# Per-expert W1/W2 sum of squares moved from the scalar engine to tensor-engine Gram matmuls, with a diagonal reduction on the vector engine

A Trainium2 kernel in raw Bass, reviewed for correctness before it was run.

## The reference

~~~python
import numpy as np
import jax
import jax.numpy as jnp
def _softmax(x, axis=-1):
    return jax.nn.softmax(x, axis=axis)
def _gelu(x):
    return jax.nn.gelu(x, approximate=True)
def _silu(x):
    return jax.nn.silu(x)
def _sigmoid(x):
    return jax.nn.sigmoid(x)
def _layernorm(x, axis=-1, eps=1e-05):
    m = jnp.mean(x, axis=axis, keepdims=True)
    v = jnp.var(x, axis=axis, keepdims=True)
    return (x - m) / jnp.sqrt(v + eps)
def _scatter_add(tgt, idx, src, axis=0):
    return tgt.at[idx].add(src)
def _segment_sum(src, seg, n):
    return jax.ops.segment_sum(src, seg, n)
kernel_name = 'mk_xattn_ffn_d1_seqx_r4_f4103c'
def setup_inputs(seed: int=0):
    np.random.seed(seed)
    _w = jnp.asarray
    def _rec_inputs():
        import jax
        import jax.numpy as jnp
        _rk = jax.random.key(seed)
        x = -7.109e-05 + 0.9999 * jax.random.normal(jax.random.fold_in(_rk, 1), (4, 512, 512), jnp.float32)
        _lenS = 512 - jax.random.randint(jax.random.fold_in(_rk, 7), (4,), 0, max(1, 512 // 4) + 1, jnp.int32)
        _lenS2 = 512 - jax.random.randint(jax.random.fold_in(_rk, 8), (4,), 0, max(1, 512 // 4) + 1, jnp.int32)
        _ctx_512P = jax.random.normal(jax.random.fold_in(_rk, 11), (4, 16, 128), jnp.float32)
        _ctx_512c = jax.random.dirichlet(jax.random.fold_in(_rk, 511), 0.3 * jnp.ones((16,), jnp.float32), (4, 512))
        _ctx_512t = jnp.einsum('bsk,bkd->bsd', _ctx_512c, _ctx_512P)
        _ctx_512t = _ctx_512t * jax.lax.rsqrt(jnp.mean(jnp.square(_ctx_512t)) + 1e-12) * 0.953939
        ctx_512 = 2.81802e-05 + 1.00001 * (_ctx_512t + 0.3 * jax.random.normal(jax.random.fold_in(_rk, 611), (4, 512, 128), jnp.float32))
        return (x, ctx_512)
    x, ctx_512 = _rec_inputs()
    def _L0_xattn_setup():
        import jax, jax.numpy as jnp
        import numpy as np
        EPS = 1e-06
        IMAGE_DIMS = 512
        key = jax.random.key(seed)
        k1, k2, k3 = jax.random.split(key, 3)
        B, I, J, D = (16, 512, 512, 128)
        p = jax.random.normal(k1, (B, I, J), dtype=jnp.float32)
        k_v = jax.random.normal(k2, (B, J, D), dtype=jnp.float32)
        W_k = jax.random.normal(k3, (D, D), dtype=jnp.float32) * (1.0 / np.sqrt(D))
        b_k = jnp.zeros((D,), dtype=jnp.float32)
        ln_gamma = jnp.ones((J,), dtype=jnp.float32)
        ln_beta = jnp.zeros((J,), dtype=jnp.float32)
        return {'p': p, 'k_v': k_v, 'W_k': W_k, 'b_k': b_k, 'ln_gamma': ln_gamma, 'ln_beta': ln_beta}
    _L0_xattn_all = _L0_xattn_setup()
    _L0_xattn_in = {k: v for k, v in _L0_xattn_all.items() if k in ('W_k', 'b_k', 'ln_gamma', 'ln_beta')}
    del _L0_xattn_all
    def _L0_ffn_setup():
        import jax, jax.numpy as jnp
        import numpy as np
        TOP_K = 2
        key = jax.random.key(seed)
        ks = jax.random.split(key, 5)
        B, T, D, E, H = (4, 512, 512, 8, 352)
        s = 1.0 / np.sqrt(D)
        sh = 1.0 / np.sqrt(H)
        return {'x': jax.random.normal(ks[0], (B, T, D), dtype=jnp.float32), 'Wg': jax.random.normal(ks[1], (E, D), dtype=jnp.float32) * s, 'W1': jax.random.normal(ks[2], (E, H, D), dtype=jnp.float32) * s, 'W2': jax.random.normal(ks[3], (E, H, D), dtype=jnp.float32) * s, 'W3': jax.random.normal(ks[4], (E, D, H), dtype=jnp.float32) * sh}
    _L0_ffn_all = _L0_ffn_setup()
    _L0_ffn_in = {k: v for k, v in _L0_ffn_all.items() if k in ('Wg', 'W1', 'W2', 'W3')}
    del _L0_ffn_all
    return {'x': x, 'ctx_512': ctx_512, 'L0_xattn_W_k': _L0_xattn_in['W_k'], 'L0_xattn_b_k': _L0_xattn_in['b_k'], 'L0_xattn_ln_gamma': _L0_xattn_in['ln_gamma'], 'L0_xattn_ln_beta': _L0_xattn_in['ln_beta'], 'L0_ffn_Wg': _L0_ffn_in['Wg'], 'L0_ffn_W1': _L0_ffn_in['W1'], 'L0_ffn_W2': _L0_ffn_in['W2'], 'L0_ffn_W3': _L0_ffn_in['W3']}
def reference(x, ctx_512, L0_xattn_W_k, L0_xattn_b_k, L0_xattn_ln_gamma, L0_xattn_ln_beta, L0_ffn_Wg, L0_ffn_W1, L0_ffn_W2, L0_ffn_W3):
    import jax
    import jax.numpy as jnp
    def _L0_xattn_ref(p, k_v, W_k, b_k, ln_gamma, ln_beta):
        import jax, jax.numpy as jnp
        import numpy as np
        EPS = 1e-06
        IMAGE_DIMS = 512
        kv = k_v @ W_k.T + b_k
        out = jnp.einsum('bij,bjd->bid', p, kv)
        scale = IMAGE_DIMS ** (-0.5)
        sim = jnp.einsum('bid,bjd->bij', out, kv) * scale
        mu = jnp.mean(sim, axis=-1, keepdims=True)
        var = jnp.var(sim, axis=-1, keepdims=True)
        sim = (sim - mu) * jax.lax.rsqrt(var + EPS) * ln_gamma + ln_beta
        attn = jax.nn.softmax(sim, axis=-1)
        return attn
    def _L0_ffn_ref(x, Wg, W1, W2, W3):
        import jax, jax.numpy as jnp
        import numpy as np
        TOP_K = 2
        E = Wg.shape[0]
        scores = jnp.einsum('btd,ed->bte', x, Wg)
        topk_s, topk_i = jax.lax.top_k(scores, TOP_K)
        probs = jax.nn.softmax(topk_s, axis=-1)
        onehot = (topk_i[..., None] == jnp.arange(E)).astype(x.dtype)
        w = jnp.einsum('btk,btke->bte', probs, onehot)
        y = jnp.zeros_like(x)
        for e in range(E):
            h = jax.nn.silu(jnp.einsum('btd,hd->bth', x, W1[e])) * jnp.einsum('btd,hd->bth', x, W2[e])
            y = y + w[..., e:e + 1] * jnp.einsum('bth,dh->btd', h, W3[e])
        return y
    x = x + _L0_xattn_ref(_layernorm(x, axis=-1), ctx_512, L0_xattn_W_k, L0_xattn_b_k, L0_xattn_ln_gamma, L0_xattn_ln_beta)
    x = x + _L0_ffn_ref(_layernorm(x, axis=-1), L0_ffn_Wg, L0_ffn_W1, L0_ffn_W2, L0_ffn_W3)
    return x
_drawn_inputs = setup_inputs
def setup_inputs(seed=0):
    import zlib
    import numpy as np
    out = dict(_drawn_inputs(seed))
    spreads = {'L0_xattn_b_k': (0.0, 2.0),
     'L0_xattn_ln_gamma': (1.0, 0.6),
     'L0_xattn_ln_beta': (0.0, 2.0)}
    factors = {'ctx_512': 2.93, 'L0_xattn_W_k': 5.095}
    for name, (base, spread) in spreads.items():
        noise = np.random.default_rng([zlib.crc32(name.encode()), seed]).standard_normal(out[name].shape)
        drawn = base * np.exp(spread * noise) if base else spread * noise
        out[name] = jnp.asarray(drawn.astype(out[name].dtype))
    for name, factor in factors.items():
        out[name] = (out[name] * factor).astype(out[name].dtype)
    return out
~~~

## The kernel before

This version passed the check below.

Parts that the change does not touch are left out, as marked.

~~~python
from contextlib import ExitStack
import numpy as np
import concourse.bass as bass
from concourse import mybir
ALU = mybir.AluOpType
ACT = mybir.ActivationFunctionType
F32, F16, BF16, I32, U32 = mybir.dt.float32, mybir.dt.float16, mybir.dt.bfloat16, mybir.dt.int32, mybir.dt.uint32
AX = mybir.AxisListType
P = 128
B, N, D = 4, 512, 512
C = 128
E, H = 8, 352
T = B * N
TPB = N // P
G = T // P
DC = D // P
HCH = [(0, 128), (128, 128), (256, 96)]
HC = len(HCH)
TOPK = 2
NT = (TOPK * T + E * (P - 1)) // P
NQ = NT + 1
ROW = D + 4
XEPS, SEPS = 1e-5, 1e-6
NTHR = T // P
W12N, W3N = DC * 2 * H, HC * D
WH = W12N // 2
RING = 4
WARM_GATHER = 28
NSCALE = 2.0 ** 10
WSCALE = 2.0 ** 15
# ... lines 31 to 34 left out
def build(nc, x, xT, ctxT, wkT, bk, gamma, beta, wgT, w12, w3, out):
    ctx = ExitStack()
    with ctx:
        def sb(name, shape, dt=F32):
            return ctx.enter_context(nc.sbuf_tensor(name, shape, dt))
        def sem(name):
            return ctx.enter_context(nc.semaphore(name))
        bank = [ctx.enter_context(nc.psum_tensor(f"bank{i}", [P, 512], F32)) for i in range(8)]
        n_table = nc.dram_tensor("n_table", [T, ROW], F32, kind="Internal").ap()
        Wp = sb("Wp", [P, E * 2 * W12N], F16)
        W3 = sb("W3", [P, E * W3N])
        wst = [W3[:, k * W12N:(k + 1) * W12N] for k in range(RING)]
        stage = sb("stage", [P, 2 * W12N])
        w3p = [stage[:, o:o + W3N].bitcast(F16) for o in (2 * W12N - W3N, DC * N)]
        xT_s = stage[:, 0:DC * N]
        ctx_s = stage[:, DC * N:DC * N + T]
        wjunk = stage[:, DC * N + T:DC * N + T + WH // 2].bitcast(BF16)
        wk_s = sb("wk_s", [P, C])
        bk_s = sb("bk_s", [P, 1])
        wg_s = sb("wg_s", [P, DC, E])
        gam_s = sb("gam_s", [P, N])
        beta_s = sb("beta_s", [P, N])
        x_s = sb("x_s", [P, TPB, D])
        kv_s = sb("kv_s", [P, N])
        kvg_s = sb("kvg_s", [P, N])
        kvj_s = sb("kvj_s", [P, TPB, C])
        G_s = sb("G_s", [P, C])
        oT_s = sb("oT_s", [P, N])
        prod_s = sb("prod_s", [P, N])
        L_s = sb("L_s", [P, 2, N])
        x1_s = sb("x1_s", [P, 2, D])
        n_s = sb("n_s", [P, 2, D])
        nT_s = sb("nT_s", [P, 2, D])
        junk = sb("junk", [P, D])
        ident = sb("ident", [P, P])
        below = sb("below", [P, P], F16)
        ones16 = sb("ones16", [P, P], F16)
        iota = sb("iota", [P, P])
        thr = sb("thr", [P, NTHR])
        tok1 = sb("tok1", [P, G])
        dump1 = sb("dump1", [P, 1])
        half = sb("half", [P, 1])
        inv_d = sb("inv_d", [P, 1])
        eps_x = sb("eps_x", [P, 1])
        spare_v = sb("spare_v", [1, 16])
        spare_a = sb("spare_a", [P, 2])
        spare_p = sb("spare_p", [1, 16])
        ones = sb("ones", [P, P])
        guard = sb("guard", [P, E])
        wsq = sb("wsq", [P, 2, 2])
        wsum = sb("wsum", [P, 2])
        wrs = sb("wrs", [P, 2])
        wrec = sb("wrec", [P, 2])
        wscale = sb("wscale", [P, E])
        winv = sb("winv", [P, E])
        winvh = sb("winvh", [P, E])
        w3sq = sb("w3sq", [P, E])
        w3sum = sb("w3sum", [P, E])
        w3rs = sb("w3rs", [P, E])
        w3sc = sb("w3sc", [P, E])
        w3rec = sb("w3rec", [P, E])
        yinv = sb("yinv", [P, E])
        zero8 = sb("zero8", [P, E])
        ksum = sb("ksum", [P, 1])
        kneg = sb("kneg", [P, 1])
# ... lines 100 to 150 left out
        hid = [x1_s[:, k, 0:H] for k in range(2)]
        hT = [n_s[:, k, 0:HC * P].bitcast(F16).rearrange("p (k c m) -> p k (c m)", k=2, m=P) for k in range(2)]
        ym = [oT_s[:, :], kvj_s[:, :, :].rearrange("p a n -> p (a n)")]
        wm = sb("wm", [P, 2])
        wsel = sb("wsel", [P, 2])
        wmul = sb("wmul", [P, 2])
        s_const = sem("s_const")
        s_key = sem("s_key")
        s_gam = sem("s_gam")
        s_cin = sem("s_cin")
        s_zst = sem("s_zst")
        s_xT = sem("s_xT")
        s_xl = [sem(f"s_xl{i}") for i in range(TPB)]
        s_w = [sem(f"s_wl{i}") for i in range(RING)]
        s_w3 = [sem(f"s_w3_{i}") for i in range(E)]
        s_wq, s_wqp, s_wsum, s_wmax, s_wrs, s_wsc, s_wrec, s_winv = [
            sem(n) for n in ("s_wq", "s_wqp", "s_wsum", "s_wmax", "s_wrs", "s_wsc", "s_wrec", "s_winv")]
        s_hi, s_lo = sem("s_hi"), sem("s_lo")
        s_w3q, s_w3qp, s_w3s, s_w3r, s_w3sc, s_w3rec, s_yinv, s_yt = [
            sem(n) for n in ("s_w3q", "s_w3qp", "s_w3s", "s_w3r", "s_w3sc", "s_w3rec", "s_yinv", "s_yt")]
        s_w3h, s_w3l = sem("s_w3h"), sem("s_w3l")
        s_stx = [sem(f"s_stx{i}") for i in range(2)]
        s_stn = [sem(f"s_stn{i}") for i in range(2)]
        s_wst = sem("s_wst")
        s_zr = sem("s_zr")
        s_ngam = sem("s_ngam")
        s_kvp, s_kv, s_kneg, s_kvc, s_kvjp, s_kvj = [sem(n) for n in ("s_kvp", "s_kv", "s_kneg", "s_kvc", "s_kvjp", "s_kvj")]
        s_Gp, s_G, s_op, s_o, s_ogp, s_prod, s_mp, s_msq, s_kvg = [
            sem(n) for n in ("s_Gp", "s_G", "s_op", "s_o", "s_ogp", "s_prod", "s_mp", "s_msq", "s_kvg")]
        s_dl, s_ed, s_wd, s_w1, s_w2, s_wi = [sem(n) for n in ("s_dl", "s_ed", "s_wd", "s_w1", "s_w2", "s_wi")]
        s_bn, s_mv, s_va, s_al, s_S, s_T, s_L, s_E, s_ei, s_x1 = [
            sem(n) for n in ("s_bn", "s_mv", "s_va", "s_al", "s_S", "s_T", "s_L", "s_E", "s_ei", "s_x1")]
# ... lines 183 to 192 left out
        NCONST = 15
# ... lines 194 to 222 left out
        FIRST, PAIRS = 3, (NT - 2 - 3) // 2
# ... lines 224 to 237 left out
        def _(eng):
# ... lines 239 to 250 left out
            def load_w12(e):
                wait(eng, s_lo, 2 * (e - RING) + 2)
                eng.dma_start(wst[e % RING], w12[e]).then_inc(s_w[e % RING], 16)
            def load_w3(e):
                first = min(E - 1, RING + (e * W3N + W3N - 1) // W12N)
# ... lines 256 to 299 left out
        def _(eng):
            eng.memset(ident[:, :], 0.0).then_inc(s_const, 1)
            eng.memset(below[:, :], 1.0).then_inc(s_const, 1)
            eng.memset(ones[:, :], 1.0).then_inc(s_const, 1)
            eng.memset(half[:, :], -0.5).then_inc(s_const, 1)
            eng.memset(inv_d[:, :], 1.0 / D).then_inc(s_const, 1)
            eng.memset(eps_x[:, :], XEPS).then_inc(s_const, 1)
            eng.memset(guard[:, :], 1e-30).then_inc(s_const, 1)
            eng.wait_ge(s_const, 7)
            eng.affine_select(out=ident[:, :], in_=ident[:, :], compare_op=ALU.not_equal, fill=1.0, base=0,
                              pattern=[[-1, P]], channel_multiplier=1).then_inc(s_const, 1)
            eng.affine_select(out=below[:, :], in_=below[:, :], compare_op=ALU.is_gt, fill=0.0, base=0,
                              pattern=[[1, P]], channel_multiplier=-1).then_inc(s_const, 1)
            eng.memset(ones16[:, :], 1.0).then_inc(s_const, 1)
            eng.memset(zero8[:, :], 0.0).then_inc(s_const, 1)
            for dst, step, n, first, mul in ((iota, 1, P, 0, 0), (thr, P, NTHR, 0, 0), (tok1, P, G, 1, 1), (dump1, 0, 1, T + 1, 1)):
                eng.iota(dst[:, :], [[step, n]], base=first, channel_multiplier=mul,
                         allow_small_or_imprecise_dtypes=True).then_inc(s_const, 1)
            def scale(b, i):
                g, k = g_of(b, i), i % 2
# ... lines 320 to 322 left out
            def norm(b, i):
                g, k = g_of(b, i), i % 2
                eng.wait_ge(s_sq, g + 1)
                eng.tensor_tensor(vd[:, k:k + 1], ssq[:, k:k + 1], inv_d[:, :], ALU.mult).then_inc(s_vd, 1)
                eng.wait_ge(s_vd, g + 1)
                eng.tensor_tensor(vr[:, k:k + 1], vd[:, k:k + 1], eps_x[:, :], ALU.add).then_inc(s_vr, 1)
                eng.wait_ge(s_vr, g + 1)
                wait(eng, s_n, g - 1)
                eng.tensor_tensor(rstd[:, k:k + 1], vr[:, k:k + 1], half[:, :], ALU.pow).then_inc(s_rs, 1)
                hold(eng, 0, (s_rs, g + 1), (s_stn[k], 16 * (b * TPB // 2 + i // 2)), (s_nTp, g - 1))
                eng.tensor_scalar(n_s[:, k, :], x1_s[:, k, :], xneg[:, k:k + 1], rstd[:, k:k + 1], ALU.add, ALU.mult).then_inc(s_n, 1)
            def gamma_keys(b):
                eng.wait_ge(s_kvc, b + 1)
                wait(eng, s_ngam, 2)
                wait(eng, s_S, TPB * b)
                eng.tensor_tensor(kvg_s[:, :], kv_s[:, :], gam_s[:, :], ALU.mult).then_inc(s_kvg, 1)
            def slot(b, i):
                bn_, in_ = lead(b, i)
# ... lines 341 to 343 left out
                if n % 2 == 1 and 0 <= (n - 1) // 2 < E:
                    k = (n - 1) // 2
                    eng.wait_ge(s_wmax, k + 1)
                    wait(eng, s_winv, 2 * (k - 1))
                    eng.tensor_tensor(wrs[:, k % 2:k % 2 + 1], wsum[:, k % 2:k % 2 + 1], half[:, :], ALU.pow).then_inc(s_wrs, 1)
                b1, i1 = lag(b, i, 1)
                if real(b1):
# ... lines 351 to 357 left out
            eng.wait_ge(s_ohq, 1)
            eng.wait_ge(s_const, NCONST)
            eng.tensor_tensor(oh_q.rearrange("p (g k) q -> p g (k q)", k=TOPK), oh_q.rearrange("p (g k) q -> p g (k q)", k=TOPK),
                              tok1[:, :, None].to_broadcast([P, G, TOPK * NQ]), ALU.mult).then_inc(s_rq, 1)
            eng.wait_ge(s_idx, 1)
            for i in range(2):
# ... lines 364 to 378 left out
            def body(j, r):
                gather(j + 1, r)
                t = 2 * j + r - 1
                if exists(t):
                    eng.tensor_copy(scol[:, 1 - r:2 - r], sidx[:, bass.ds(t, 1)]).then_inc(s_scc, 1)
                    hold(eng, 2, (s_scc, t + 1), (s_y, t + 1), (s_sct, 16 * t))
                    eng.indirect_dma_start(out=out, out_offset=bass.IndirectOffsetOnAxis(ap=scol[:, 1 - r:2 - r], axis=0),
                                           in_=ym[1 - r], in_offset=None, compute_op=ALU.add).then_inc(s_sct, 16)
            gather(0, 0)
            gather(0, 1)
            eng.wait_ge(s_w3s, 1)
            eng.tensor_tensor(w3rs[:, :], w3sum[:, :], half[:, 0:1].to_broadcast([P, E]), ALU.pow).then_inc(s_w3r, 1)
            eng.wait_ge(s_idx, 2)
            expert_tiles(eng, body)
        @block.scalar
        def _(eng):
            eng.wait_ge(s_const, 4)
            eng.activation(spare_a[:, 0:1], half[:, :], ACT.Exp)
            def kv_evac(b):
                eng.wait_ge(s_kvp, b + 1)
                wait(eng, s_kvg, b)
                wait(eng, s_kneg, b)
                eng.activation(kv_s[:, :], bank[0][:, :], ACT.Identity, bias=bk_s[:, 0:1], accum_out=ksum[:, 0:1]).then_inc(s_kv, 1)
            def kvj_evac(b):
                eng.wait_ge(s_kvjp, b + 1)
# ... lines 404 to 416 left out
            def slot(b, i):
# ... lines 418 to 423 left out
                if real(b):
# ... lines 425 to 427 left out
                    eng.activation(L_s[:, k, :], L_s[:, k, :], ACT.Exp, scale=-1.0, bias=lmin[:, k:k + 1],
                                   accum_out=esum[:, k:k + 1]).then_inc(s_E, 1)
                bn_, in_ = lead(b, i)
                if real(bn_):
                    scaled(bn_, in_)
                b1, i1 = lag(b, i, 1)
                if real(b1):
                    g, k = g_of(b1, i1), i1 % 2
                    eng.wait_ge(s_xn, g + 1)
                    wait(eng, s_vd, g - 1)
                    wait(eng, s_sq, g)
                    eng.activation(junk[:, :], x1_s[:, k, :], ACT.Square, bias=xneg[:, k:k + 1],
                                   accum_out=ssq[:, k:k + 1]).then_inc(s_sq, 1)
                if i == 2 and real(b + 1):
                    o_evac(b + 1)
                if i == 3 and real(b + 2):
                    kv_evac(b + 2)
                if i == 0 and real(b + 1):
                    kvj_evac(b + 1)
                if real(b3) and i3 == 3:
                    eng.wait_ge(s_dl, b3 + 1)
                    cols = bass.ds(b3 * TPB, TPB)
                    eng.activation(edl[:, cols], dlt[:, cols], ACT.Exp).then_inc(s_ed, 1)
            def squares(k, h):
                eng.wait_ge(s_w[k % RING], 16 * (k // RING + 1))
                wait(eng, s_wqp, k - 1)
                wait(eng, s_wq, 2 * k + h)
                eng.activation(wjunk, wst[k % RING][:, h * WH:(h + 1) * WH], ACT.Square,
                               accum_out=wsq[:, k % 2, h:h + 1]).then_inc(s_wq, 1)
            def weights(n):
                if n // 2 + 1 < E:
                    squares(n // 2 + 1, n % 2)
                k, h = n // 2 - 1, n % 2
                if 0 <= k < E:
                    eng.wait_ge(s_wsc, k + 1)
                    eng.activation(Wp[:, 2 * k * W12N + h * WH:2 * k * W12N + (h + 1) * WH], wst[k % RING][:, h * WH:(h + 1) * WH],
                                   ACT.Copy, scale=wscale[:, k:k + 1]).then_inc(s_hi, 1)
            eng.wait_ge(s_key, 16 * 3)
            kv_evac(0)
            kvj_evac(0)
            o_evac(0)
            squares(0, 0)
            squares(0, 1)
            batches(slot, None, weights)
            for e in range(E):
                eng.wait_ge(s_w3[e], 16)
                wait(eng, s_w3q, e)
                eng.activation(w3junk, W3[:, e * W3N:(e + 1) * W3N], ACT.Square, accum_out=w3sq[:, e:e + 1]).then_inc(s_w3q, 1)
            eng.activation(spare_a[:, 1:2], half[:, :], ACT.Silu)
            def mT_evac(j, r):
                t = 2 * j + r
                if exists(t):
                    eng.wait_ge(s_mTp, t + 1)
                    wait(eng, s_bp, t - 1)
                    eng.activation(nTm[r][:, 0:D], bank[5][:, :], ACT.Copy, scale=NSCALE).then_inc(s_mT, 1)
            def w3_high(t, r, e, c):
                if not exists(t):
                    return
# ... lines 486 to 512 left out
            eng.wait_ge(s_tab, 1)
            eng.wait_ge(s_winv, 2 * E)
            mT_evac(0, 0)
            mT_evac(0, 1)
# ... lines 517 to 519 left out
        def _(eng):
            def centre_keys(b):
                eng.wait_ge(s_kv, b + 1)
                eng.tensor_scalar(kneg[:, :], ksum[:, :], -1.0 / N, None, ALU.mult).then_inc(s_kneg, 1)
                eng.wait_ge(s_kneg, b + 1)
                eng.tensor_scalar(kv_s[:, :], kv_s[:, :], kneg[:, 0:1], None, ALU.add).then_inc(s_kvc, 1)
            def gram_copy(b):
                eng.wait_ge(s_Gp, b + 1)
                wait(eng, s_ogp, b)
                eng.tensor_scalar(G_s[:, :], bank[0][:, 0:C], 1.0 / N, None, ALU.mult).then_inc(s_G, 1)
            def square_in(b):
                eng.wait_ge(s_ogp, b + 1)
                eng.wait_ge(s_o, b + 1)
                wait(eng, s_mp, b)
                eng.tensor_tensor(prod_s[:, :], bank[0][:, :], oT_s[:, :], ALU.mult).then_inc(s_prod, 1)
            def mean_square(b):
                eng.wait_ge(s_mp, b + 1)
                eng.tensor_scalar(msq[:, :], bank[1][:, 0:TPB], N * SEPS * XEPS, None, ALU.add).then_inc(s_msq, 1)
            def x_stats(b, i):
                g, k = g_of(b, i), i % 2
# ... lines 540 to 543 left out
            def scale_in(b, i):
# ... lines 545 to 547 left out
                wait(eng, s_al, g - 1)
                eng.tensor_scalar(va[:, k:k + 1], mv[:, k, 1:2], N * SEPS, msq[:, i:i + 1], ALU.mult, ALU.add).then_inc(s_va, 1)
            def router(b):
                cols = bass.ds(b * TPB, TPB)
                eng.wait_ge(s_ti, TPB * (b + 1) + 1)
                eng.tensor_tensor(dlt[:, cols], top[:, :, 1],
                                  top[:, :, 0], ALU.subtract).then_inc(s_dl, 1)
                eng.tensor_copy(wrow[:, cols, 2:4], topi[:, :, 0:2]).then_inc(s_wi, 1)
            def router_weights(b):
                cols = bass.ds(b * TPB, TPB)
                eng.wait_ge(s_ed, b + 1)
                eng.tensor_scalar(wden[:, cols], edl[:, cols], 1.0, None, ALU.add).then_inc(s_wd, 1)
                eng.wait_ge(s_wd, b + 1)
                w1 = wrow[:, cols, 0:1].rearrange("p g a -> p (g a)")
                w2 = wrow[:, cols, 1:2].rearrange("p g a -> p (g a)")
                eng.reciprocal(w1, wden[:, cols]).then_inc(s_w1, 1)
                eng.wait_ge(s_w1, b + 1)
                eng.tensor_tensor(w2, edl[:, cols], w1, ALU.mult).then_inc(s_w2, 1)
            def weight_sums(k):
                eng.wait_ge(s_wqp, k + 1)
                wait(eng, s_wrs, k - 1)
                cols = slice(k % 2, k % 2 + 1)
                eng.tensor_reduce(wsum[:, cols], bank[7][:, E:E + 2], AX.X, ALU.add).then_inc(s_wsum, 1)
                eng.wait_ge(s_wsum, k + 1)
                eng.tensor_tensor(wsum[:, cols], wsum[:, cols], guard[:, 0:1], ALU.max).then_inc(s_wmax, 1)
            def weight_scale(k):
                eng.wait_ge(s_wrs, k + 1)
                r = wrs[:, k % 2:k % 2 + 1]
                eng.tensor_scalar(wscale[:, k:k + 1], r, WSCALE, None, ALU.mult).then_inc(s_wsc, 1)
                eng.tensor_scalar(winvh[:, k:k + 1], r, 2.0 ** 7 / (WSCALE * NSCALE), None, ALU.mult).then_inc(s_winv, 1)
                eng.reciprocal(wrec[:, k % 2:k % 2 + 1], r).then_inc(s_wrec, 1)
                eng.wait_ge(s_wrec, k + 1)
                eng.tensor_scalar(winv[:, k:k + 1], wrec[:, k % 2:k % 2 + 1], 1.0 / (WSCALE * NSCALE), None, ALU.mult).then_inc(s_winv, 1)
            def weights(n):
                if n % 2 == 1 and 0 <= (n - 1) // 2 < E:
                    weight_scale((n - 1) // 2)
                k, h = (n - 3) // 2, (n - 3) % 2
                if 0 <= k < E:
                    eng.wait_ge(s_hi, 2 * k + h + 1)
                    cols = slice(h * WH, (h + 1) * WH)
                    high = Wp[:, 2 * k * W12N:(2 * k + 1) * W12N]
                    low = Wp[:, (2 * k + 1) * W12N:(2 * k + 2) * W12N]
                    eng.scalar_tensor_tensor(low[:, cols], wst[k % RING][:, cols], wscale[:, k:k + 1], high[:, cols],
                                             ALU.mult, ALU.subtract).then_inc(s_lo, 1)
            def slot(b, i):
                if i == 3 and real(b + 1):
# ... lines 594 to 605 left out
                if real(b1):
# ... lines 607 to 613 left out
                    eng.scalar_tensor_tensor(x1_s[:, k, :], L_s[:, k, :], einv[:, k:k + 1], x_s[:, i1, :], ALU.mult, ALU.add,
                                             accum_out=xsum[:, k:k + 1]).then_inc(s_x1, 1)
                    eng.wait_ge(s_x1, g + 1)
                    eng.tensor_scalar(xneg[:, k:k + 1], xsum[:, k:k + 1], -1.0 / D, None, ALU.mult).then_inc(s_xn, 1)
                if i == TPB - 1 and real(bn_):
                    mean_square(bn_)
# ... lines 620 to 627 left out
                if real(b3):
                    g = g_of(b3, i3)
                    eng.wait_ge(s_scp, g + 3)
                    eng.wait_ge(s_ti, g + 1)
                    eng.tensor_copy(sc[:, :], bank[7][:, 0:E]).then_inc(s_sc, 1)
                    hold(eng, 5, (s_sc, g + 2))
                    eng.max(top[:, i3, :], sc[:, :]).then_inc(s_top, 1)
                    hold(eng, 6, (s_top, g + 1))
                    eng.max_index(topi[:, i3, :], top[:, i3, :], sc[:, :]).then_inc(s_ti, 1)
                    if i3 == 3:
                        router(b3)
                        if b < B:
                            router_weights(b3)
                if n % 2 == 0 and 0 <= n // 2 < E:
                    weight_sums(n // 2)
            eng.memset(spare_v[:, 12:13], 0.0).then_inc(s_scp, 1)
            eng.memset(spare_v[:, 13:14], 0.0).then_inc(s_scp, 1)
            eng.memset(spare_v[:, 14:15], 0.0).then_inc(s_sc, 1)
            eng.memset(spare_v[:, 15:16], 0.0).then_inc(s_ti, 1)
            centre_keys(0)
            eng.wait_ge(s_gam, 16 * 2)
            eng.tensor_scalar(gam_s[:, :], gam_s[:, :], -1.0, None, ALU.mult).then_inc(s_ngam, 1)
            eng.tensor_scalar(beta_s[:, :], beta_s[:, :], -1.0, None, ALU.mult).then_inc(s_ngam, 1)
            gram_copy(0)
            batches(slot)
            steps = [0]
            def then(ins):
                steps[0] += 1
                ins.then_inc(s_r, 1)
                eng.wait_ge(s_r, steps[0])
            eng.wait_ge(s_const, NCONST)
            eng.wait_ge(s_wi, B)
            eng.wait_ge(s_op, B)
            eng.tensor_tensor(oh[:, :, :, :], wrow[:, :, 2:4, None].to_broadcast([P, G, TOPK, E]),
                              iota[:, None, None, 0:E].to_broadcast([P, G, TOPK, E]), ALU.is_equal).then_inc(s_oh, 1)
            router_weights(B - 1)
            eng.wait_ge(s_cntp, 1)
            then(eng.tensor_reduce(cnt[:, :], bank[1][:, 0:G * TOPK * E].rearrange("p (c e) -> p e c", e=E), AX.X, ALU.add))
            then(eng.tensor_tensor(cmp_n[:, :, :], cnt[:, :, None].to_broadcast([P, E, NTHR]),
                                   thr[:, None, :].to_broadcast([P, E, NTHR]), ALU.is_gt))
            then(eng.tensor_reduce(ntile[:, :], cmp_n[:, :, :], AX.X, ALU.add))
            then(eng.tensor_tensor_scan(tend[:, :], ntile[:, :], zero8[:, :], 0.0, ALU.add, ALU.add))
# ... lines 670 to 684 left out
            eng.tensor_tensor(oh_q, qf[:, :, None].to_broadcast([P, G * TOPK, NQ]),
                              iota[:, None, 0:NQ].to_broadcast([P, G * TOPK, NQ]), ALU.is_equal).then_inc(s_ohq, 1)
            for h in range(2):
                cols = slice(h * G * TOPK // 2, (h + 1) * G * TOPK // 2)
                eng.tensor_tensor(oh_r[:, cols, :], rf[:, cols, None].to_broadcast([P, G * TOPK // 2, P]),
                                  iota[:, None, :].to_broadcast([P, G * TOPK // 2, P]), ALU.is_equal).then_inc(s_ohr, 1)
            then(eng.tensor_tensor(cmp_t, iota[:, 0:NQ, None].to_broadcast([P, NQ, E]),
                                   tend[:, None, :].to_broadcast([P, NQ, E]), ALU.is_ge))
# ... lines 693 to 695 left out
            eng.wait_ge(s_tab, 1)
            eng.tensor_scalar(gidx[:, :], bank[2][:, 0:NQ], -1.0, 0.0, ALU.add, ALU.max).then_inc(s_idx, 1)
            then(eng.tensor_scalar(tfree[:, 0:NQ], bank[2][:, 0:NQ], 0.0, dump1[:, 0:1], ALU.is_equal, ALU.mult))
            eng.scalar_tensor_tensor(sidx[:, :], bank[2][:, 0:NQ], -1.0, tfree[:, 0:NQ], ALU.add, ALU.add).then_inc(s_idx, 1)
            def w3_scale():
                eng.wait_ge(s_w3qp, 1)
                eng.tensor_tensor(w3sum[:, :], bank[4][:, 0:E], guard[:, :], ALU.max).then_inc(s_w3s, 1)
                eng.wait_ge(s_w3r, 1)
                eng.tensor_scalar(w3sc[:, :], w3rs[:, :], WSCALE, None, ALU.mult).then_inc(s_w3sc, 1)
                eng.reciprocal(w3rec[:, :], w3rs[:, :]).then_inc(s_w3rec, 1)
                eng.wait_ge(s_winv, 2 * E)
                eng.scalar_tensor_tensor(yinv[:, :], winv[:, :], 2.0 ** 28, winv[:, :], ALU.mult, ALU.mult).then_inc(s_yt, 1)
                eng.wait_ge(s_yt, 1)
                eng.wait_ge(s_w3rec, 1)
                eng.tensor_tensor(yinv[:, :], yinv[:, :], w3rec[:, :], ALU.mult).then_inc(s_yinv, 1)
            def w3_low(t, r, e, c):
                if not exists(t):
                    return
                eng.wait_ge(s_w3h, HC * t + c + 1)
                eng.scalar_tensor_tensor(w3p[r][:, W3N + c * D:W3N + (c + 1) * D], W3[:, bass.ds(e * W3N + c * D, D)],
                                         w3sc[:, bass.ds(e, 1)], w3p[r][:, c * D:(c + 1) * D], ALU.mult, ALU.subtract).then_inc(s_w3l, 1)
            def low_rows(j, r):
                t = 2 * j + r
# ... lines 719 to 723 left out
            def tile(j, r):
                t = 2 * j + r
                e = None
                if exists(t):
# ... lines 728 to 730 left out
                    eng.tensor_scalar(wsel[:, :], ng[r][:, D + 2:D + 4], ecol[:, bass.ds(t, 1)], yinv[:, bass.ds(e, 1)],
                                      ALU.is_equal, ALU.mult).then_inc(s_ws, 1)
                    hold(eng, 7, (s_ws, t + 1), (s_y, t - 1))
                    eng.tensor_tensor_reduce(wmul[:, :], wsel[:, :], ng[r][:, D:D + 2], 1.0, 0.0, ALU.mult, ALU.add,
# ... lines 735 to 739 left out
                if exists(t):
                    eng.wait_ge(s_a, t + 1)
                    eng.wait_ge(s_bp, t + 1)
                    wait(eng, s_hTp, t - 1)
                    eng.scalar_tensor_tensor(hid[r], bank[2 + r][:, 0:H], winvh[:, bass.ds(e, 1)], act_a[r], ALU.mult, ALU.mult).then_inc(s_h, 1)
                    if not second(j + (1 if r else 0), 1 - r):
                        low_rows(j + (1 if r else 0), 1 - r)
# ... lines 747 to 755 left out
        def _(eng):
# ... lines 757 to 759 left out
            def keys(b):
                wait(eng, s_prod, b)
                eng.matmul(bank[0][:, :], wk_s[:, :], ctx_s[:, bass.ds(b * N, N)], start=True, stop=True).then_inc(s_kvp, 1)
            def turn_keys(b):
                eng.wait_ge(s_kvc, b + 1)
                wait(eng, s_msq, b)
                for c in range(TPB):
                    mm = eng.transpose(bank[1][:, c * C:(c + 1) * C], kv_s[:, c * P:(c + 1) * P], ident[:, :])
                mm.then_inc(s_kvjp, 1)
            def gram(b):
                eng.wait_ge(s_kvj, b + 1)
                eng.wait_ge(s_kv, b + 1)
                for c in range(TPB):
                    mm = eng.matmul(bank[0][:, 0:C], kvj_s[:, c, :], kvj_s[:, c, :], start=(c == 0), stop=(c == TPB - 1))
                mm.then_inc(s_Gp, 1)
            def outs(b):
                eng.wait_ge(s_xT, 16 * (b + 1))
                eng.wait_ge(s_kvj, b + 1)
                for c in range(DC):
                    mm = eng.matmul(bank[1][:, :], kvj_s[:, c, :], xT_s[:, c * N:(c + 1) * N], start=(c == 0), stop=(c == DC - 1))
                mm.then_inc(s_op, 1)
            def gram_outs(b):
                eng.wait_ge(s_G, b + 1)
                eng.wait_ge(s_o, b + 1)
                eng.matmul(bank[0][:, :], G_s[:, :], oT_s[:, :], start=True, stop=True).then_inc(s_ogp, 1)
            def squares(b):
                eng.wait_ge(s_prod, b + 1)
                for i in range(TPB):
                    mm = eng.matmul(bank[1][:, i:i + 1], prod_s[:, i * P:(i + 1) * P], ones[:, 0:1], start=True, stop=True)
                mm.then_inc(s_mp, 1)
            def sims(b, i):
                g = g_of(b, i)
                eng.wait_ge(s_o, b + 1)
                eng.wait_ge(s_kvg, b + 1)
                wait(eng, s_T, g - TPB + 1)
                eng.matmul(bank[2 + i][:, :], oT_s[:, i * P:(i + 1) * P], kvg_s[:, :], start=True, stop=True).then_inc(s_S, 1)
            def turn_n(b, i):
                if real(b):
                    g, k = g_of(b, i), i % 2
                    eng.wait_ge(s_n, g + 1)
                    wait(eng, s_nT, g)
                    for c in range(DC):
                        mm = eng.transpose(bank[6][:, c * P:(c + 1) * P], n_s[:, k, c * P:(c + 1) * P], ident[:, :])
                    mm.then_inc(s_nTp, 1)
            def weight_norms(k, n):
                wait(eng, s_sc, n - 3 if n > 4 else 0)
                eng.wait_ge(s_wq, 2 * k + 2)
                eng.matmul(bank[7][:, E:E + 2], ones[:, :], wsq[:, k % 2, :], start=True, stop=True).then_inc(s_wqp, 1)
            def slot(b, i):
                draining = b >= B
                n = TPB * (b + 1) + i - (TPB - 1)
                if draining:
                    turn_n(*lag(b, i, 2))
                if i == 3 and real(b + 1):
                    squares(b + 1)
                if i == 1 and real(b + 1):
                    gram(b + 1)
                if n % 2 == 0 and 0 <= n // 2 < E:
                    weight_norms(n // 2, n)
                if n % 2 == 1 and 0 <= n // 2 < E:
                    eng.wait_ge(s_wsum, n // 2 + 1)
                b3, i3 = lag(b, i, 3)
                if real(b3):
                    g = g_of(b3, i3)
                    eng.wait_ge(s_nT, g + 1)
                    eng.wait_ge(s_sc, g + 1)
                    for c in range(DC):
                        mm = eng.matmul(bank[7][:, 0:E], nT_s[:, i3 % 2, c * P:(c + 1) * P], wg_s[:, c, :], start=(c == 0), stop=(c == DC - 1))
                    mm.then_inc(s_scp, 1)
                ba, ia = lead(b, i, 2)
                if real(ba) and i != 2:
                    sims(ba, ia)
                if not draining:
                    turn_n(*lag(b, i, 2))
                if i == 1 and real(b + 1):
                    outs(b + 1)
                if i == 2 and real(b + 1):
                    gram_outs(b + 1)
                    sims(ba, ia)
                if i == 3 and real(b + 2):
                    keys(b + 2)
                if i == 0 and real(b + 1):
                    turn_keys(b + 1)
            eng.wait_ge(s_const, NCONST)
            eng.wait_ge(s_key, 16 * 3)
            keys(0)
            turn_keys(0)
            gram(0)
            outs(0)
            gram_outs(0)
            sims(0, 0)
            eng.wait_ge(s_cin, 16 * 2)
            batches(slot)
            eng.wait_ge(s_oh, 1)
            eng.matmul(bank[0][:, 0:G * E], below[:, :], oh[:, :, 0, :], start=True, stop=False)
            for s in range(1, G):
                for k in range(TOPK):
                    eng.matmul(bank[0][:, s * E:G * E], ones16[:, :], oh[:, 0:G - s, k, :], start=False,
                               stop=False, skip_group_check=True)
            eng.matmul(bank[0][:, 0:G * E], below[:, :], oh[:, :, 1, :], start=False, stop=True)
            eng.matmul(bank[1][:, 0:G * TOPK * E], ones16[:, :], oh[:, :, :, :].rearrange("p g k e -> p (g k e)"),
                       start=True, stop=True).then_inc(s_cntp, 1)
            eng.wait_ge(s_rq, 1)
            for c in range(G * TOPK):
                if c % G == 0:
                    eng.wait_ge(s_ohr, c // G + 1)
                mm = eng.matmul(bank[2][:, 0:NQ], oh_r[:, c, :], oh_q[:, c, :], start=(c == 0), stop=(c == G * TOPK - 1))
            mm.then_inc(s_tab, 1)
            warm(oh[:, :, :, :].rearrange("p g k e -> p (g k e)"), WARM_GATHER)
            def turn_rows(j, r):
# ... lines 870 to 875 left out
                for c in range(DC):
                    mm = eng.transpose(bank[5][:, c * P:(c + 1) * P], ng[r][:, c * P:(c + 1) * P], ident[:, :])
                mm.then_inc(s_mTp, 1)
            def up(e, which, r):
                for c in range(DC):
# ... lines 881 to 886 left out
            def tile(j, r):
# ... lines 888 to 893 left out
                if exists(t - 1):
                    eng.wait_ge(s_h, t)
                    wait(eng, s_hl, t - 1)
                    for c, (h0, n) in enumerate(HCH):
                        mm = eng.transpose(bank[6][0:n, c * P:(c + 1) * P], hid[1 - r][:, h0:h0 + n], ident[:, :])
                    mm.then_inc(s_hTp, 1)
                if exists(t):
                    wait(eng, s_h, t - 1)
# ... lines 902 to 904 left out
                if exists(t - 1):
# ... lines 906 to 908 left out
                    for c, (h0, n) in enumerate(HCH):
                        h_high, h_low = [hT[1 - r][0:n, k, c * P:(c + 1) * P] for k in range(2)]
                        w_high, w_low = [w3p[1 - r][0:n, k * W3N + c * D:k * W3N + (c + 1) * D] for k in range(2)]
                        for k, (h_, w_) in enumerate(((h_high, w_high), (h_low, w_high), (h_high, w_low))):
                            mm = eng.matmul(bank[4 if r else 7][:, :], h_, w_, start=(c == 0 and k == 0),
                                            stop=(c == HC - 1 and k == 2))
                    mm.then_inc(s_yp, 1)
            eng.wait_ge(s_et, 1)
            eng.wait_ge(s_lo, 2 * E)
            turn_rows(0, 0)
            turn_rows(0, 1)
            eng.wait_ge(s_w3q, E)
            eng.matmul(bank[4][:, 0:E], ones[:, :], w3sq[:, :], start=True, stop=True).then_inc(s_w3qp, 1)
            expert_tiles(eng, tile)
def kernel(x, ctx_512, L0_xattn_W_k, L0_xattn_b_k, L0_xattn_ln_gamma, L0_xattn_ln_beta, L0_ffn_Wg, L0_ffn_W1, L0_ffn_W2, L0_ffn_W3):
# ... lines 924 to 944 left out
    aps = [nc.dram_tensor(f"in_{k}", v.shape, F32, kind="ExternalInput").ap() for k, v in arrays.items()]
    out = nc.dram_tensor("out_0", [T + P, D], F32, kind="ExternalOutput").ap()
# ... lines 947 to 950 left out
~~~

## The change

The change takes the Square passes over the expert weights off the scalar engine. The tensor engine multiplies each 128-column block of the staged weights by itself, using the upper bf16 half of every fp32 word, and accumulates the eleven blocks of each half in spare columns of bank 7. The vector engine multiplies the two Gram blocks by the identity and sums them to get one partial per partition, which the existing ones-matmul then totals. The total only chooses a scale that is later undone by its own inverse, so truncation to bf16 is acceptable.

~~~diff
--- before.py
+++ after.py
@@ -47,9 +47,9 @@
         stage = sb("stage", [P, 2 * W12N])
         w3p = [stage[:, o:o + W3N].bitcast(F16) for o in (2 * W12N - W3N, DC * N)]
         xT_s = stage[:, 0:DC * N]
         ctx_s = stage[:, DC * N:DC * N + T]
-        wjunk = stage[:, DC * N + T:DC * N + T + WH // 2].bitcast(BF16)
+        wjunk = stage[:, DC * N + T:DC * N + T + P].bitcast(BF16).rearrange("p (h m) -> p h m", m=P)
         wk_s = sb("wk_s", [P, C])
         bk_s = sb("bk_s", [P, 1])
         wg_s = sb("wg_s", [P, DC, E])
         gam_s = sb("gam_s", [P, N])
@@ -80,9 +80,9 @@
         spare_a = sb("spare_a", [P, 2])
         spare_p = sb("spare_p", [1, 16])
         ones = sb("ones", [P, P])
         guard = sb("guard", [P, E])
-        wsq = sb("wsq", [P, 2, 2])
+        wsq = sb("wsq", [P, 2])
         wsum = sb("wsum", [P, 2])
         wrs = sb("wrs", [P, 2])
         wrec = sb("wrec", [P, 2])
         wscale = sb("wscale", [P, E])
@@ -162,10 +162,10 @@
         s_xT = sem("s_xT")
         s_xl = [sem(f"s_xl{i}") for i in range(TPB)]
         s_w = [sem(f"s_wl{i}") for i in range(RING)]
         s_w3 = [sem(f"s_w3_{i}") for i in range(E)]
-        s_wq, s_wqp, s_wsum, s_wmax, s_wrs, s_wsc, s_wrec, s_winv = [
-            sem(n) for n in ("s_wq", "s_wqp", "s_wsum", "s_wmax", "s_wrs", "s_wsc", "s_wrec", "s_winv")]
+        s_wg, s_wq, s_wqp, s_wmax, s_wrs, s_wsc, s_wrec, s_winv = [
+            sem(n) for n in ("s_wg", "s_wq", "s_wqp", "s_wmax", "s_wrs", "s_wsc", "s_wrec", "s_winv")]
         s_hi, s_lo = sem("s_hi"), sem("s_lo")
         s_w3q, s_w3qp, s_w3s, s_w3r, s_w3sc, s_w3rec, s_yinv, s_yt = [
             sem(n) for n in ("s_w3q", "s_w3qp", "s_w3s", "s_w3r", "s_w3sc", "s_w3rec", "s_yinv", "s_yt")]
         s_w3h, s_w3l = sem("s_w3h"), sem("s_w3l")
@@ -447,17 +447,9 @@
                 if real(b3) and i3 == 3:
                     eng.wait_ge(s_dl, b3 + 1)
                     cols = bass.ds(b3 * TPB, TPB)
                     eng.activation(edl[:, cols], dlt[:, cols], ACT.Exp).then_inc(s_ed, 1)
-            def squares(k, h):
-                eng.wait_ge(s_w[k % RING], 16 * (k // RING + 1))
-                wait(eng, s_wqp, k - 1)
-                wait(eng, s_wq, 2 * k + h)
-                eng.activation(wjunk, wst[k % RING][:, h * WH:(h + 1) * WH], ACT.Square,
-                               accum_out=wsq[:, k % 2, h:h + 1]).then_inc(s_wq, 1)
             def weights(n):
-                if n // 2 + 1 < E:
-                    squares(n // 2 + 1, n % 2)
                 k, h = n // 2 - 1, n % 2
                 if 0 <= k < E:
                     eng.wait_ge(s_wsc, k + 1)
                     eng.activation(Wp[:, 2 * k * W12N + h * WH:2 * k * W12N + (h + 1) * WH], wst[k % RING][:, h * WH:(h + 1) * WH],
@@ -465,10 +457,8 @@
             eng.wait_ge(s_key, 16 * 3)
             kv_evac(0)
             kvj_evac(0)
             o_evac(0)
-            squares(0, 0)
-            squares(0, 1)
             batches(slot, None, weights)
             for e in range(E):
                 eng.wait_ge(s_w3[e], 16)
                 wait(eng, s_w3q, e)
@@ -562,15 +552,20 @@
                 w2 = wrow[:, cols, 1:2].rearrange("p g a -> p (g a)")
                 eng.reciprocal(w1, wden[:, cols]).then_inc(s_w1, 1)
                 eng.wait_ge(s_w1, b + 1)
                 eng.tensor_tensor(w2, edl[:, cols], w1, ALU.mult).then_inc(s_w2, 1)
+            def weight_squares(k):
+                eng.wait_ge(s_wg, 2 * k + 2)
+                wait(eng, s_wqp, k - 1)
+                wait(eng, s_wq, k)
+                eng.tensor_tensor_reduce(wjunk[:, :, :], bank[7][:, 2 * P:4 * P].rearrange("p (h m) -> p h m", m=P),
+                                         ident[:, None, :].to_broadcast([P, 2, P]), 1.0, 0.0, ALU.mult, ALU.add,
+                                         wsq[:, k % 2:k % 2 + 1]).then_inc(s_wq, 1)
             def weight_sums(k):
                 eng.wait_ge(s_wqp, k + 1)
                 wait(eng, s_wrs, k - 1)
                 cols = slice(k % 2, k % 2 + 1)
-                eng.tensor_reduce(wsum[:, cols], bank[7][:, E:E + 2], AX.X, ALU.add).then_inc(s_wsum, 1)
-                eng.wait_ge(s_wsum, k + 1)
-                eng.tensor_tensor(wsum[:, cols], wsum[:, cols], guard[:, 0:1], ALU.max).then_inc(s_wmax, 1)
+                eng.tensor_tensor(wsum[:, cols], bank[7][:, E:E + 1], guard[:, 0:1], ALU.max).then_inc(s_wmax, 1)
             def weight_scale(k):
                 eng.wait_ge(s_wrs, k + 1)
                 r = wrs[:, k % 2:k % 2 + 1]
                 eng.tensor_scalar(wscale[:, k:k + 1], r, WSCALE, None, ALU.mult).then_inc(s_wsc, 1)
@@ -639,8 +634,10 @@
                         if b < B:
                             router_weights(b3)
                 if n % 2 == 0 and 0 <= n // 2 < E:
                     weight_sums(n // 2)
+                if n % 2 == 1 and 0 < n // 2 + 1 < E:
+                    weight_squares(n // 2 + 1)
             eng.memset(spare_v[:, 12:13], 0.0).then_inc(s_scp, 1)
             eng.memset(spare_v[:, 13:14], 0.0).then_inc(s_scp, 1)
             eng.memset(spare_v[:, 14:15], 0.0).then_inc(s_sc, 1)
             eng.memset(spare_v[:, 15:16], 0.0).then_inc(s_ti, 1)
@@ -648,8 +645,10 @@
             eng.wait_ge(s_gam, 16 * 2)
             eng.tensor_scalar(gam_s[:, :], gam_s[:, :], -1.0, None, ALU.mult).then_inc(s_ngam, 1)
             eng.tensor_scalar(beta_s[:, :], beta_s[:, :], -1.0, None, ALU.mult).then_inc(s_ngam, 1)
             gram_copy(0)
+            eng.wait_ge(s_const, NCONST)
+            weight_squares(0)
             batches(slot)
             steps = [0]
             def then(ins):
                 steps[0] += 1
@@ -802,10 +801,19 @@
                         mm = eng.transpose(bank[6][:, c * P:(c + 1) * P], n_s[:, k, c * P:(c + 1) * P], ident[:, :])
                     mm.then_inc(s_nTp, 1)
             def weight_norms(k, n):
                 wait(eng, s_sc, n - 3 if n > 4 else 0)
-                eng.wait_ge(s_wq, 2 * k + 2)
-                eng.matmul(bank[7][:, E:E + 2], ones[:, :], wsq[:, k % 2, :], start=True, stop=True).then_inc(s_wqp, 1)
+                eng.wait_ge(s_wq, k + 1)
+                eng.matmul(bank[7][:, E:E + 1], ones[:, :], wsq[:, k % 2:k % 2 + 1], start=True, stop=True).then_inc(s_wqp, 1)
+            def weight_gram(k, h):
+                eng.wait_ge(s_w[k % RING], 16 * (k // RING + 1))
+                wait(eng, s_wq, k)
+                pairs = wst[k % RING].bitcast(BF16).rearrange("p (n two) -> p n two", two=2)
+                for c in range(h * WH // P, (h + 1) * WH // P):
+                    cols = pairs[:, c * P:(c + 1) * P, 1]
+                    mm = eng.matmul(bank[7][:, (2 + h) * P:(3 + h) * P], cols, cols, start=(c == h * WH // P),
+                                    stop=(c == (h + 1) * WH // P - 1))
+                mm.then_inc(s_wg, 1)
             def slot(b, i):
                 draining = b >= B
                 n = TPB * (b + 1) + i - (TPB - 1)
                 if draining:
@@ -816,9 +824,9 @@
                     gram(b + 1)
                 if n % 2 == 0 and 0 <= n // 2 < E:
                     weight_norms(n // 2, n)
                 if n % 2 == 1 and 0 <= n // 2 < E:
-                    eng.wait_ge(s_wsum, n // 2 + 1)
+                    eng.wait_ge(s_wmax, n // 2 + 1)
                 b3, i3 = lag(b, i, 3)
                 if real(b3):
                     g = g_of(b3, i3)
                     eng.wait_ge(s_nT, g + 1)
@@ -839,16 +847,20 @@
                 if i == 3 and real(b + 2):
                     keys(b + 2)
                 if i == 0 and real(b + 1):
                     turn_keys(b + 1)
+                if n >= 0 and n // 2 + 1 < E:
+                    weight_gram(n // 2 + 1, n % 2)
             eng.wait_ge(s_const, NCONST)
             eng.wait_ge(s_key, 16 * 3)
             keys(0)
             turn_keys(0)
             gram(0)
             outs(0)
             gram_outs(0)
             sims(0, 0)
+            weight_gram(0, 0)
+            weight_gram(0, 1)
             eng.wait_ge(s_cin, 16 * 2)
             batches(slot)
             eng.wait_ge(s_oh, 1)
             eng.matmul(bank[0][:, 0:G * E], below[:, :], oh[:, :, 0, :], start=True, stop=False)
~~~

## The check

The check is the build for the chip, then a run in the instruction-level simulator with its race detector on. The run must end, and the outputs must be finite and agree with the reference within bounds. The ways it can end:

A. it passes
B. a data race: two accesses to the same memory (SBUF, PSUM or DRAM) that nothing orders, a PSUM bank conflict among them
C. a semaphore race: a wait that different increments can meet, or an increment or clear that is not ordered with a wait and can change what the wait sees
D. deadlock or hang: instructions wait on each other for ever, whether the build finds the cycle, the simulator stops, or the run times out
E. NaN or inf turns up in an output or on the way
F. wrong values: finite, but they differ from the reference by more than the check allows
G. a read of memory that was never written or still holds another tile's data, or an access out of bounds
H. the build refuses the kernel: no space, an operand or instruction that the hardware rules do not allow, or a check of the builder such as low-precision accumulation
I. the chip stops the program with an error

## The review, before the run

**Slot numbering.** `n = TPB * (b + 1) + i - (TPB - 1)` is 4b+i+1. PE issues `weight_gram(k, 0)` at the end of slot 2k-2 and `weight_gram(k, 1)` at the end of slot 2k-1. DVE runs `weight_squares(k)` at the end of slot 2k-1. `weight_norms(k)` and `weight_sums(k)` run in slot 2k. Expert 0's Gram and `weight_squares(0)` are done before the slots.

**Bank 7 (highest risk).** PE writes columns 0:8 (scores), 8:9 (norm) and 256:512 (Gram). DVE reads all three. The Trainium skill's PSUM page says a TensorE write and a VectorE read collide by bank and quadrant, even at disjoint columns.

The old code respected this. `weight_norms` waits on `s_sc` although it writes columns that the score copy never reads. Odd slots waited on `s_wsum` before writing scores.

The new `weight_gram` waits only on `s_w[k % RING]` and `wait(eng, s_wq, k)`. The second wait orders it after `weight_squares(k-1)`, which `weight_norms(k-1)` had already required. Nothing orders it after the other two DVE reads of the same slot.

- Slot 0: PE issues `weight_norms(0)`, `sims(0,1)`, `keys(1)`, then `weight_gram(1, 0)`. Its waits are `s_w[1] >= 16` and `s_wq >= 1`. `keys(1)` waits on `s_prod >= 1`, which DVE produces to feed `squares(0)`, before `weight_sums(0)`. DVE is released by `s_wqp >= 1` and reads `bank[7][:, E:E + 1]`. The wait on `s_wmax` comes only in slot 1, after the Gram has been issued.
- Every even slot 2k-2 up to 12 repeats this for `weight_sums(k-1)`.
- From slot 4 on, the scores raise `s_scp` and DVE runs `eng.tensor_copy(sc[:, :], bank[7][:, 0:E])`. PE reaches `weight_gram` at the end of that slot without waiting for this copy's `s_sc`. The next `s_sc` wait is in slot n+1. This affects slots 4 to 13.

The intervening `sims` and `turn_n` wait on products of earlier stages, not on this slot's score copy or norm read. These pairs are unordered.

**Gram blocks against their reader: safe.** `s_wg` rises once per half, and `weight_squares(k)` waits for 2k+2. Gram k+1 waits for `s_wq >= k+1`. Slot 2k's bank 7 work starts with `weight_norms(k)` waiting for `s_wq >= k+1`, so its write follows the diagonal read.

**Accumulation flags: safe.** Each group is contiguous on PE. A later `start=True` clears bits but keeps data, and the old norm result was already read after a later score start.

**`wsq`, `wsum`: safe.** Two columns alternate. `wait(eng, s_wqp, k - 1)` protects the first and `s_wrs` the second.

**`wst` ring: safe.** ACT and DVE do not wait on `s_w` directly, but the path s_w, Gram, s_wg, s_wq, s_wqp, s_wmax, s_wrs, s_wsc orders their reads. Reloads wait on `s_lo`, which follows that path.

**`wjunk`: safe.** It occupies stage words 4096 to 4223, clear of `xT_s` and `ctx_s`. The later `w3p[0]` user follows through the same chain.

**Deadlock: none found.** DVE's odd-slot tail waits on PE's same-slot tail, whose visible needs come from earlier DVE work. The omitted slot lines leave a small doubt.

**Shapes and dtypes.** WH is 1408, exactly 11 blocks of 128. Index 1 of each pair is the upper half of a little-endian fp32 word. `tensor_tensor_reduce` has one PSUM input, an fp32 accumulator and a bf16 scratch output, so a precision refusal is only a small risk. `ident` is covered by the added `NCONST` wait.

**Numerics: safe.** Truncation shifts the sum by under two percent. `wscale`, `winv`, `winvh` and `yinv` all derive from the same `r`.

The least trustworthy place is `weight_gram` at the end of the PE slot, against `weight_sums` and the score copy.

A 15%, B 73%, C 2%, D 3%, E 1%, F 2%, G 1%, H 2%, I 1%

Forecast: B

## The result

The version failed with a data race.

~~~text
PsumBankConflict: PSUM bank conflict (core 0): DVE READ(bank7) and the earlier PE WRITE(bank7) both use PSUM bank 7, partitions 0-31, and nothing orders them: the earlier instruction is PE instruction #55 and engine DVE is only synchronized with PE instructions through #44. Two engines may not access one 2048-byte PSUM bank within the same 32-partition quadrant at the same time, reads included and whether or not their bytes overlap (here partitions 0-127 on PE and 0-127 on DVE): the bank is one single-ported RAM per partition and the hardware does not arbitrate. On trn2 the NEFF runs to completion and NRT reports TRAINIUM_NC_ERROR_TYPE_PSUM_COLLISION (NRT_EXEC_COMPLETED_WITH_ERR, code 1004), a colliding read can return corrupted data and a colliding Activation or DVE write is mostly dropped; measured for every pairing of a PE write, an Activation read or write and a DVE read or write in one block, clean across quadrants and across banks. Order the two with a semaphore wait, or put them on different banks. (neuron-cc's scheduler fences such pairs, in a pass concourse does not run; Tile serializes the accesses to each PSUM bank.)
Prior Instruction I-2569 :  PE Matmult out=[dt.float32@bank7_set+256:[[512, 128], [1, 128]]] in=[dt.bfloat16@W3_set+8193:[[24576, 128], [2, 128]], dt.bfloat16@W3_set+8193:[[24576, 128], [2, 128]]] start_tensor_calc=False stop_tensor_calc=True tile_size=(128, 128) tile_position=(0, 0)  update:S[s_wg]++1
Current Instruction I-1381 : DVE TensorTensor wait:S[s_wqp]>=1 out=[dt.float32@wsum_set:[[2, 128], [1, 1]]] in=[dt.float32@bank7_set+8:[[512, 128], [1, 1]], dt.float32@guard_set:[[8, 128], [1, 1]]] op=AluOpType.max  update:S[s_wmax]++1
~~~

## The repair

A later version passed the same check. Against the failing version:

~~~diff
--- before.py
+++ after.py
@@ -556,18 +556,19 @@
             def weight_squares(k):
                 eng.wait_ge(s_wg, 2 * k + 2)
                 wait(eng, s_wqp, k - 1)
                 wait(eng, s_wq, k)
                 eng.tensor_tensor_reduce(wjunk[:, :, :], bank[7][:, 2 * P:4 * P].rearrange("p (h m) -> p h m", m=P),
                                          ident[:, None, :].to_broadcast([P, 2, P]), 1.0, 0.0, ALU.mult, ALU.add,
                                          wsq[:, k % 2:k % 2 + 1]).then_inc(s_wq, 1)
             def weight_sums(k):
                 eng.wait_ge(s_wqp, k + 1)
+                eng.wait_ge(s_wg, min(2 * k + 3, 2 * E))
                 wait(eng, s_wrs, k - 1)
                 cols = slice(k % 2, k % 2 + 1)
                 eng.tensor_tensor(wsum[:, cols], bank[7][:, E:E + 1], guard[:, 0:1], ALU.max).then_inc(s_wmax, 1)
             def weight_scale(k):
                 eng.wait_ge(s_wrs, k + 1)
                 r = wrs[:, k % 2:k % 2 + 1]
                 eng.tensor_scalar(wscale[:, k:k + 1], r, WSCALE, None, ALU.mult).then_inc(s_wsc, 1)
                 eng.tensor_scalar(winvh[:, k:k + 1], r, 2.0 ** 7 / (WSCALE * NSCALE), None, ALU.mult).then_inc(s_winv, 1)
                 eng.reciprocal(wrec[:, k % 2:k % 2 + 1], r).then_inc(s_wrec, 1)
@@ -820,18 +821,21 @@
                     turn_n(*lag(b, i, 2))
                 if i == 3 and real(b + 1):
                     squares(b + 1)
                 if i == 1 and real(b + 1):
                     gram(b + 1)
                 if n % 2 == 0 and 0 <= n // 2 < E:
                     weight_norms(n // 2, n)
                 if n % 2 == 1 and 0 <= n // 2 < E:
                     eng.wait_ge(s_wmax, n // 2 + 1)
+                if n >= 0 and n // 2 + 1 < E:
+                    wait(eng, s_sc, n - 3 if n > 4 else 0)
+                    weight_gram(n // 2 + 1, n % 2)
                 b3, i3 = lag(b, i, 3)
                 if real(b3):
                     g = g_of(b3, i3)
                     eng.wait_ge(s_nT, g + 1)
                     eng.wait_ge(s_sc, g + 1)
                     for c in range(DC):
                         mm = eng.matmul(bank[7][:, 0:E], nT_s[:, i3 % 2, c * P:(c + 1) * P], wg_s[:, c, :], start=(c == 0), stop=(c == DC - 1))
                     mm.then_inc(s_scp, 1)
                 ba, ia = lead(b, i, 2)
@@ -842,20 +846,18 @@
                 if i == 1 and real(b + 1):
                     outs(b + 1)
                 if i == 2 and real(b + 1):
                     gram_outs(b + 1)
                     sims(ba, ia)
                 if i == 3 and real(b + 2):
                     keys(b + 2)
                 if i == 0 and real(b + 1):
                     turn_keys(b + 1)
-                if n >= 0 and n // 2 + 1 < E:
-                    weight_gram(n // 2 + 1, n % 2)
             eng.wait_ge(s_const, NCONST)
             eng.wait_ge(s_key, 16 * 3)
             keys(0)
             turn_keys(0)
             gram(0)
             outs(0)
             gram_outs(0)
             sims(0, 0)
             weight_gram(0, 0)
~~~

## Which parts matter

Each of these was run through the same check:

- only the part of the repair at lines 565 to 565 (from `wait(eng, s_wrs, k - 1)`) of the failing version: failed with a data race, as before
- only the part of the repair at lines 829 to 829 (from `b3, i3 = lag(b, i, 3)`) of the failing version: failed with a data race, as before
- only the part of the repair at lines 851 to 852 (from `if n >= 0 and n // 2 + 1 < E:`) of the failing version: deadlocked ("DeadlockException: Deadlock detected! / simulate(): machine quiescent with 11 timeline(s) still parked — deadlock: /   core 0 I-1398: parked on SemWait { wait: SyncWait { sync_type: semaphore, id: 122, ant_name: Some("s_wg"), wait_mode: sem_ge_imm, wait_value: Some(4), wait_reg: None }, receive_overhead_ns: 11 }")
- the repair without its part at lines 565 to 565 (from `wait(eng, s_wrs, k - 1)`) of the failing version: failed with a data race, as before
- the repair without its part at lines 829 to 829 (from `b3, i3 = lag(b, i, 3)`) of the failing version: deadlocked ("DeadlockException: Deadlock detected! / simulate(): machine quiescent with 12 timeline(s) still parked — deadlock: /   core 0 I-1382: parked on SemWait { wait: SyncWait { sync_type: semaphore, id: 122, ant_name: Some("s_wg"), wait_mode: sem_ge_imm, wait_value: Some(3), wait_reg: None }, receive_overhead_ns: 7 }")
- the repair without its part at lines 851 to 852 (from `if n >= 0 and n // 2 + 1 < E:`) of the failing version: failed with a data race, as before

## Why

**The pair in the message.** The prior instruction writes `bank7_set+256` and reads `W3_set+8193` as bf16. Offset 8193 is the odd half of fp32 word 4096. With W12N = 2816, expert 1 starts at word 2816, and 4096 = 2816 + 10·128. So this is block c = 10, the last block of `weight_gram(1, 0)`.

The current instruction writes column 0 of `wsum`, reads `bank7_set+8` and waits for `s_wqp>=1`. That is `weight_sums(0)`.

**Order of events.** In slot n = 0, PE issues `squares(0)`, `weight_norms(0, 0)`, `sims(0,1)`, `keys(1)` and, last, `weight_gram(1, 0)`. Counting the visible PE calls from the start gives 37 before the slots, 42 at the norm matmul and 44 at `keys(1)`. The eleven Gram matmuls are then #45 to #55.

This matches "PE instruction #55" and "through #44", assuming the left-out lines issue no PE instruction. `weight_sums(0)` itself waits only for the norm matmul. The path that carries DVE to #44 is not in the printed lines.

In the other direction, `weight_gram` waits on `s_w` and on `wait(eng, s_wq, k)`, which says only that the diagonal read of expert k−1 is done. PE waits for `s_wmax` in slot 1, after the Gram is issued. Nothing orders the norm read and the Gram write. Both use bank 7 on all partitions; the columns are disjoint, but that does not help.

By the code, `eng.tensor_copy(sc[:, :], bank[7][:, 0:E])` in slot n is likewise unordered against the Gram at the end of slot n, from slot 4 on.

**The repair.** All three parts are needed.

- `eng.wait_ge(s_wg, min(2 * k + 3, 2 * E))` puts the norm read of expert k behind Gram half (k+1, 0), the (2k+3)th increment. Alone it still raced; the score copies are what the code leaves open then. The repair without it also raced. By the printed lines it matters in slot 2, and in slot 0 unless the unprinted path to #44, which is `keys(1)`, already carries DVE past the moved Gram. From slot 4 the score copy's wait on `s_scp` already follows the moved Gram.
- The new call before the score matmuls places the Gram after the odd slot's `s_wmax` wait and ahead of the scores. The score copy waits for `s_scp`, so it now follows the Gram.
- Removing the call at the end of the slot takes away the unordered copy. With both calls kept, every slot's Gram runs twice, `s_wg` counts double, and the run raced.

The two deadlocks come from having no Gram in the slots. `s_wg` stays at 2 after the two calls before `batches(slot)`. With the removal alone, the parked wait wants 4, as `weight_squares(1)` does. With the new wait as well, it wants 3, as `weight_sums(0)` does.

This is a cure, because each Gram write and each norm read or score copy of bank 7 now has a semaphore between them. The added `wait(eng, s_sc, n - 3 if n > 4 else 0)` looks redundant. In even slots `weight_norms` has just made the same wait, and in odd slots `s_wmax` comes from a DVE instruction after that copy. A repair without this line was not run.

**Not settled.** The partial runs that raced print no message, so which pair each one hit is read from the code.

## On a chip

It would do harm if the two overlap in time: the Trainium skill's PSUM page reports that a TensorE write against a VectorE read in one bank and quadrant raises `PSUM_COLLISION` (status 1004), disjoint columns included, and that colliding reads mostly get wrong data. By the code, a corrupted `wsum` would scale some weight partitions by a factor that the per-token `winv` and `yinv` do not undo, and a corrupted score copy could change the routing. No chip run is shown.

## The review in hindsight

The forecast was right, and the failing pair is the review's first listed case: slot 0, `weight_gram(1, 0)` against the read in `weight_sums(0)`. The deciding step was to list every DVE read of bank 7, not only the reader of the Gram columns, and to ask which wait in `weight_gram` covers each one. That gave "Nothing orders it after the other two DVE reads of the same slot".

It also compared the old code's guards, the `s_sc` wait in `weight_norms` and the `s_wsum` wait before odd-slot scores, with the unguarded new writer.

The second case, the score copies from slot 4 on, fits the run in which the new `s_wg` wait alone still raced, although that run prints no pair. The run failed at a slot 0 pair, so it does not test the review's finding of no deadlock for the version as written. No real flaw stands out.

## What to carry to other kernels

When a change adds a new writer to a PSUM bank that already has users, check it against every other engine's access to that bank and quadrant, not only against the reader of its own columns. The Trainium skill's PSUM page gives bank and quadrant as the unit of conflict. Check each pair in both directions and in the first slots, where a stage that normally supplies the order may not have started. When such a call is moved, move it once: here keeping both calls still raced, and dropping both left semaphore waits that nothing could meet.
